# A change to a kernel

A Trainium2 kernel in raw Bass. Each change is traced through the code before it is run; then its result is given, and at the end why.

## The inputs

The reference program's inputs, by name, type and shape:

~~~text
x: float32 [64, 64, 16, 16]
L0_conv_gamma1: float32 [64]
L0_conv_beta1: float32 [64]
L0_conv_w1: float32 [64, 64, 3, 3]
L0_conv_gamma2: float32 [64]
L0_conv_beta2: float32 [64]
L0_conv_w2: float32 [64, 64, 3, 3]
L0_conv_pat: int32 [3, 3]
L0_ffn_router_w: float32 [8, 64]
L0_ffn_w1: float32 [8, 682, 64]
L0_ffn_w2: float32 [8, 64, 682]
L0_ffn_w3: float32 [8, 682, 64]
~~~

## The kernel

This version passes the check below. Parts that the changes do not touch are left out, as marked.

~~~python
from contextlib import ExitStack
import concourse.bass as bass
from concourse import mybir
ALU = mybir.AluOpType
ACT = mybir.ActivationFunctionType
AX = mybir.AxisListType
F32 = mybir.dt.float32
F32R = mybir.dt.float32r
BF16 = mybir.dt.bfloat16
I32 = mybir.dt.int32
ROUND = 1.5 * 2.0 ** 23
LEVELS = 15.0
NOT_CHOSEN = -1e30
def conv_moe_kernel(nc, x, gamma1, beta1, w1, gamma2, beta2, w2, pat, router_w, ew1, ew2, ew3, out):
    N, C, H, W = x.shape
    E, HID, _ = ew1.shape
    HW = H * W
    HALF = N // 2
    S = 512
    IMG = S // HW
    NS = HALF * HW // S
    G = S // 128
    GH = 2 * G
    NP = NS // 2
    GP = 2 * GH
    TOK = N * HW
    TAPS = 9
    ROW = C + 2
    T = 512
    TH = T // 2
    REG = TOK + T
    DUMMY = E * REG
    SNAPS = (4, 6, 8, 10, 12, 14, NS)
    FULL = [(2 * TOK * n // NS - E * (T - 1)) // T // 2 * 2 for n in SNAPS]
    AHEAD = SNAPS[0] + 2
    NF = FULL[-1]
    NH = ((2 * TOK - NF * T) // TH + E - 1 + 1) // 2 * 2
    NT = NF + NH // 2
    NPAD = E * (TH // 128)
    HT = HID // 128
    HR = HID - HT * 128
    KT = HT + 1
    WST = (2 * HT + 1) * 128
    LV = len(SNAPS)
    TAIL3 = 64
    assert NS == 16 and C == 64 and E == 8 and KT == 6 and HR <= 64 and NT % 2 == 0 and NPAD % 4 == 0
# ... lines 47 to 51 left out
    w2sc = nc.dram_tensor("expert_w2", [E * 128, KT * C], F32).ap()
    with ExitStack() as ctx:
        def sb(name, shape, dt=F32):
            return ctx.enter_context(nc.sbuf_tensor(name, shape, dt))
        def sem(name):
            return ctx.enter_context(nc.semaphore(name))
        bank = [ctx.enter_context(nc.psum_tensor(f"bank{i}", [128, 512], F32)) for i in range(8)]
# ... lines 59 to 63 left out
        before = sb("before", [128, 128], BF16)
        ident_bf = sb("ident_bf", [128, 128], BF16)
# ... lines 66 to 75 left out
        xb = sb("x_all", [128, NS * S])
        yb = sb("y_and_rows", [128, NS * GH * ROW])
        rows_all = yb[:, :].rearrange("p (s g r) -> p s g r", s=NS, g=GH)
        cb = sb("conv1_all", [128, NS * S])
        gb = sb("gamma_beta", [128, 4])
        bn = sb("bn_stats", [128, 2, NS, 6])
        mv = sb("bn_mean_var", [128, 2, 2])
        mv2 = sb("bn_moments", [128, 2, 2])
        bt = sb("bn_tmp", [128, 2, 4])
        aff = sb("bn_affine", [128, 2, 2])
        wc = sb("conv_w", [C, 2, C * TAPS])
        wmax = sb("conv_w_max", [C, 2])
# ... lines 88 to 95 stand in the diff
        qpad = [sb(f"quant_padded{u}", [128, IMG, H + 2, W + 2], BF16) for u in range(2)]
        sq = sb("squares", [128, 2, S])
        wide = sb("rstd_wide", [128, GP, C])
        st = sb("stats", [128, 4, GP])
        x1 = [sb(f"x1_{u}", [128, S]) for u in range(2)]
        rows = [sb(f"rows_now{u}", [128, GH * ROW]) for u in range(2)]
        slot_f = sb("slot_f", [128, 2, GP])
        slot_all = sb("slot_all", [128, NS, 2 * GH], I32)
        slot = [sb(f"slot_now{u}", [128, 2 * GH], I32) for u in range(2)]
# ... lines 105 to 109 left out
        lg = sb("logits", [128, NS, GH, E])
        top2 = sb("second_minus_first", [128, NS, GH])
# ... lines 112 to 115 left out
        mm = sb("route_pref", [128, GP])
# ... lines 117 to 120 left out
        bases = sb("base_by_pair", [128, NP, E])
        counts = sb("base_by_level", [128, LV, E])
        gate = sb("gates", [128, 2, NS, GH])
        gsum = sb("gate_sum", [128, NS, GH])
# ... lines 125 to 130 left out
        tmap = sb("tile_map", [1, 4, 128], I32)
        padf = sb("pad_slot_f", [128, TH // 128, E])
        padi = sb("pad_slot", [128, TH // 128, E], I32)
        pads = [sb(f"pad_now{u}", [128, 1], I32) for u in range(2)]
        wr = sb("w13_rows", [128, 2, HT, C])
        wt = sb("w13_tail", [128, C])
        wr2 = sb("w2_rows", [C, HID])
        wsp = sb("w13_split", [128, 2 * HT + 1, 2, C], F32R)
        wstk = sb("w13_stacked", [128, WST], F32R)
        w2s = sb("w2_stacked", [128, KT, C])
        wbuf = [[sb(f"w13_{u}", [128, WST], F32R)[:, :] for u in range(2)]]
        w2buf = [[sb(f"w2_{u}", [128, KT, C])[:, :, :] for u in range(2)]]
        wbuf.append([wsp[:, :, :, :].rearrange("p t d c -> p (t d c)"), wstk[:, :]])
        w2buf.append([yb[:, u * KT * C:(u + 1) * KT * C].rearrange("p (k c) -> p k c", k=KT) for u in range(2)])
        free = [0]
        def carve(*shape):
            n = 1
            for d in shape:
                n *= d
            v = cb[:, free[0]:free[0] + n]
            free[0] += n
            assert free[0] <= NS * S
            if len(shape) == 1:
                return v
            names = "abc"[:len(shape)]
            return v.rearrange(f"p ({' '.join(names)}) -> p {' '.join(names)}",
                               **{names[i]: shape[i] for i in range(1, len(shape))})
# ... lines 158 to 164 stand in the diff
        dest_all = sb("dest_all", [128, NT, 4], I32)
        destc = [sb(f"dest_now{u}", [128, 4], I32) for u in range(2)]
        xT = [[sb(f"xT_{p}_{u}", [128, T], F32R) for u in range(2)] for p in ("hi_lo", "lo_hi")]
        RING = 4
        yk = [[yb[:, (RING * k + v) * GP * C:(RING * k + v + 1) * GP * C] for v in range(RING)] for k in range(2)]
        x_in = [sem(f"x_in{u}") for u in range(2)]
        small_in = sem("small_in")
# ... lines 172 to 174 left out
        zero_p = sem("zeroed_pool")
# ... lines 176 to 183 left out
        y_rdy = sem("y_ready")
        x_res = sem("x_plus_y_done")
        staged = sem("rows_staged")
        th_rdy = sem("tanh_ready")
        wm_rdy = sem("wmax_ready")
        wmt_rdy = sem("wmax_turned")
# ... lines 190 to 196 stand in the diff
        agg_rdy = sem("moments_ready")
        pr_rdy = sem("moments_paired")
        bsd_rdy = sem("bn_sd_ready")
        bva_rdy = sem("bn_var_ready")
        aff_rdy = sem("affine_ready")
        y_cen = sem("centred_copied")
        q_rdy = sem("quant_affine_ready")
        qp_rdy = sem("quant_padded_ready")
        cv_rdy = sem("conv_ready")
        c1_rdy = sem("conv1_copied")
        x1_rdy = sem("x1_ready")
        x1_kept = sem("x1_kept")
        rT_rdy = sem("rows_turned")
        lg_rdy = sem("logits_ready")
# ... lines 211 to 217 left out
        rr_rdy = sem("router_rows_centred")
        rT2 = sem("router_turned")
# ... lines 220 to 239 left out
        xt_rdy = sem("xT_ready")
        xt_sb = sem("xT_copied")
# ... lines 242 to 244 left out
        mul_rdy = sem("hidden_ready")
        w2_rdy = sem("w2_done")
        y_sb = sem("y_copied")
        ro_rdy = sem("rows_out_ready")
        yr_sb = sem("y_rows_ready")
# ... lines 250 to 262 left out
        def stripe(t, s):
            return t[:, bass.ds(s * S, S)]
# ... lines 265 to 279 left out
        def pairs(eng, step):
            step(0, first=True)
            with eng.Fori(1, NP - 2) as p:
                step(p)
            step(NP - 2, last=2)
            step(NP - 1, last=1)
        def tiles(eng, tile):
            tile(0, 0, (0, 0, 0), first=True)
# ... lines 288 to 296 left out
            with eng.Fori(NF // 2, NT // 2 - 1) as pair_:
                j = 2 * pair_
                tile(j, 0, (1, 1, 1))
                tile(j + 1, 1, (1, 1, 1))
# ... lines 301 to 307 stand in the diff
            return bank[6 + b % 2]
        cen_ps, bc_ps, var_ps = [bank[0:2], bank[2:4]], bank[4:6], bank[6:8]
        wmt_ps, wma_ps = bank[5][0:2, 0:C], bank[5][0:C, C:C + 2]
        sqs = [sq[:, :, :], cb[:, 0:2 * S].rearrange("p (u n) -> p u n", u=2)]
        rT_ps, lg_ps, pos_ps = bank[2:4], bank[4][:, 0:GP * E], bank[5][:, 0:(GP + 1) * E]
        fin_ps = [bank[0:2], bank[2:4]]
        def gate_of(k, p):
            return gate[:, k, bass.ds(2 * p, 2), :].rearrange("p a g -> p (a g)").unsqueeze(2).broadcast_to([128, GP, C])
        NSMALL = 2 + 1 + 1
        block = ctx.enter_context(nc.Block())
        @block.sync
        def _(sp):
            for p in range(NP):
                if p >= 2:
                    sp.wait_ge(x_in[p % 2], 32 * (p // 2))
                for h in range(2):
                    sp.dma_start(xb[64 * h:64 * h + 64, 2 * S * p:2 * S * (p + 1)]
                                 .rearrange("c (i p) -> c i p", i=2 * IMG), xv[h, p]).then_inc(x_in[p % 2], 16)
# ... lines 326 to 332 stand in the diff
                    sp.dma_start(gb[64 * h:64 * h + 64, k:k + 1],
                                 v.rearrange("(c a) -> c a", a=1)).then_inc(gb_in, 16)
            sp.wait_ge(const_v, 1)
            sp.dma_start(xs[DUMMY:DUMMY + TH, :].rearrange("(p g) c -> p g c", g=2),
                         pad_rows[:]).then_inc(dummy_out, 16)
            sp.wait_ge(w_zero, 1)
            def weights_in(e):
                for k, w in enumerate((ew1, ew3)):
                    we = w.rearrange("e h c -> e (h c)")
                    sp.dma_start(wr[:, k, :, :].rearrange("p t c -> p (t c)"),
                                 we[bass.ds(e, 1), 0:HT * 128 * C].rearrange("a (p n) -> (a p) n", p=128)
                                 ).then_inc(w_in, 16)
                    sp.dma_start(wt[TAIL3 * k:TAIL3 * k + HR, :],
                                 we[bass.ds(e, 1), HT * 128 * C:HID * C].rearrange("a (p n) -> (a p) n", p=HR)
                                 ).then_inc(w_in, 16)
            def weights2_in(e):
                sp.dma_start(wr2[:], ew2[bass.ds(e, 1), :, :].rearrange("a c h -> (a c) h")).then_inc(w2_in, 16)
            def weights_out(e):
                sp.dma_start(wsc[bass.ds(e * 128, 128), :], wstk[:].bitcast(F32)).then_inc(w_out, 16)
                sp.dma_start(w2sc[bass.ds(e * 128, 128), :], w2s[:].rearrange("p k c -> p (k c)")).then_inc(w_out, 16)
            weights_in(0)
            weights2_in(0)
            with sp.Fori(0, E - 1) as e:
                sp.wait_ge(ws_rdy, 2 * e + 2)
                weights_in(e + 1)
                sp.wait_ge(wt_sb, 4 * e + 4)
                weights2_in(e + 1)
                weights_out(e)
            sp.wait_ge(wt_sb, 4 * E)
            weights_out(E - 1)
            sp.wait_ge(dummy_out, 16)
            sp.wait_ge(tmap_rdy, 1)
            sp.wait_ge(w_out, 32 * E)
            def scattered(stripes):
                for u in range(2):
                    sp.wait_ge(scat[u], 16 * 2 * GH * (stripes // 2))
            def load_rows(j, u, two=0):
                sp.wait_ge(split_rdy, j + 1)
                n = T >> two
                for i in range(1 + two):
                    at = tmap[0:1, two, bass.ds(2 * j - 2 * NF + i if two else j, 1)]
                    src = sp.value_load(at, min_val=0, max_val=DUMMY if two else DUMMY - T)
                    sp.dma_start(xrow[u][:, 2 * i:2 * i + n // 128, :],
                                 xs[bass.ds(src, n), :].rearrange("(p g) c -> p g c", g=n // 128)
                                 ).then_inc(xr_in[i][u], 16)
            def load_weights(j, u, two=0, first=False):
                for i in range(1 + two):
                    at = tmap[0:1, 2 + two, bass.ds(2 * j - 2 * NF + i if two else j, 1)]
                    exp = sp.value_load(at, min_val=0, max_val=(E - 1) * 128)
                    if not first and i == 0:
                        sp.wait_ge(h1_rdy, KT * j - KT)
                    sp.dma_start(wbuf[i][u].bitcast(F32), wsc[bass.ds(exp, 128), :]).then_inc(wt_in[i][u], 16)
                    if not first and i == 0:
                        sp.wait_ge(w2_rdy, KT // 2 * j - KT // 2 + 2)
                    sp.dma_start(w2buf[i][u].rearrange("p k c -> p (k c)"), w2sc[bass.ds(exp, 128), :]
                                 ).then_inc(wt_in[i][u], 16)
            scattered(SNAPS[0])
            for u in range(2):
                load_rows(u, u)
                load_weights(u, u, first=True)
            for u in range(2):
                load_rows(2 + u, u)
            for level in range(LV):
                if level:
                    scattered(SNAPS[level])
                with sp.Fori(FULL[level - 1] // 2 - 1 if level else 1, FULL[level] // 2 - 1) as pair_:
# ... lines 399 to 402 left out
            sp.wait_ge(tmap_rdy, 2)
            for u in range(2):
                sp.wait_ge(pad_out[u], 16 * NPAD // 2)
            for u in range(2):
                load_weights(NF - 2 + u, u)
                load_rows(NF + u, u, two=1)
            with sp.Fori(NF // 2, NT // 2 - 1) as pair_:
                j = 2 * pair_
                for u in range(2):
                    load_weights(j + u, u, two=1)
                    load_rows(j + u + 2, u, two=1)
            for u in range(2):
                load_weights(NT - 2 + u, u, two=1)
            for u in range(2):
                sp.wait_ge(y_out[u], 64 * (NT // 2))
            def results(p, v):
                sp.wait_ge(fin_rdy, 2 * p + 2)
                for k in range(2):
                    sp.dma_start(yk[k][v].rearrange("q (i n) -> q i n", i=2),
                                 yout[bass.ds(p * 4 * S + k * TOK, 4 * S), :]
                                 .rearrange("(i q g) c -> q i (g c)", i=2, g=GH)).then_inc(yk_in[v], 16)
            with sp.Fori(0, NP // RING) as turn:
                for v in range(RING):
                    results(RING * turn + v, v)
            sp.wait_ge(o_out, 32 * NP)
        @block.gpsimd
        def _(pool):
            def made(ins, n=[0]):
                n[0] += 1
                ins.then_inc(p_step, 1)
                pool.wait_ge(p_step, n[0])
            made(nc.gpsimd.memset(ident[:], 0.0))
            made(nc.gpsimd.affine_select(out=ident[:], in_=ident[:], compare_op=ALU.not_equal, fill=1.0,
                                         base=0, pattern=[[-1, 128]], channel_multiplier=1))
            made(nc.gpsimd.tensor_copy(ident_bf[:], ident[:]))
            made(nc.gpsimd.memset(before[:], 1.0))
            made(nc.gpsimd.affine_select(out=before[:], in_=before[:], compare_op=ALU.is_gt, fill=0.0,
                                         base=0, pattern=[[1, 128]], channel_multiplier=-1))
            iota = lambda t, pattern, base, cm: made(nc.gpsimd.iota(t, pattern=pattern, base=base,
# ... lines 442 to 446 left out
            iota(pad_off[:], [[128, TH // 128], [0, E]], 0, 1)
            iota(token0[:], [[2 * S, 2], [1, GH]], 0, GH)
            made(nc.gpsimd.memset(ones_bf[:], 1.0))
            pool.sem_inc(const_p, 1)
# ... lines 451 to 457 stand in the diff
                wait_apart(pool, slot_rdy, s + 1)
                if not isinstance(s, int) or s >= 2:
                    wait_apart(pool, scat[u], (s - u) * 128)
                nc.gpsimd.tensor_copy(rows[u][:], rows_all[:, bass.ds(s, 1)].rearrange("p a g r -> p (a g r)"))
# ... lines 462 to 479 left out
            def scatter_y(j, u):
                wait_apart(pool, yr_sb, j + 3)
# ... lines 482 to 499 left out
            late = NS - AHEAD
# ... lines 501 to 525 left out
            with pool.Fori(0, NP // RING) as turn:
# ... lines 527 to 529 left out
        def _(act):
# ... lines 531 to 533 left out
            act.wait_ge(small_in, 16 * NSMALL)
            nc.scalar.activation(wc[:], wc[:], ACT.Tanh).then_inc(th_rdy, 1)
            def square(p):
                v = p % 2
                for u in range(2):
# ... lines 539 to 543 left out
                    nc.scalar.activation(stripe(yb, s), cen_ps[v][u][:], ACT.Copy).then_inc(y_cen, 1)
# ... lines 545 to 547 left out
            def levels(n):
                if n == 0:
                    act.wait_ge(wrec_rdy, 1)
                    for k in range(2):
                        ins = nc.scalar.activation(wc[:, k, :], wc[:, k, :], ACT.Copy, bias=0.5, scale=wrec[:, k:k + 1])
                elif n == 1:
                    act.wait_ge(wq_rdy, 1)
                    ins = nc.scalar.activation(wc[:], wc[:], ACT.Copy, bias=ROUND, scale=LEVELS)
# ... lines 556 to 577 stand in the diff
                                     bias=aff[:, l, 1:2], scale=aff[:, l, 0:1]).then_inc(q_rdy, 1)
            def keep_conv1(s, u):
                act.wait_ge(cv_rdy, s + 3)
                nc.scalar.activation(stripe(cb, s), conv_ps[u][:], ACT.Copy).then_inc(c1_rdy, 1)
            act.wait_ge(bva_rdy, 1)
            nc.scalar.activation(bt[:, 0, 1:2], bt[:, 0, 0:1], ACT.Sqrt).then_inc(bsd_rdy, 1)
            act.wait_ge(aff_rdy, 1)
            pipelined(act, lambda s, u: affine(0, s, u), keep_conv1, NS)
            act.wait_ge(bva_rdy, 2)
            nc.scalar.activation(bt[:, 1, 1:2], bt[:, 1, 0:1], ACT.Sqrt).then_inc(bsd_rdy, 1)
            act.wait_ge(aff_rdy, 2)
            def squares(p):
                for u in range(2):
                    s = 2 * p + u
                    act.wait_ge(x1_rdy, s + 3)
                    nc.scalar.activation(stripe(xb, s), x1[u][:], ACT.Copy).then_inc(x1_kept, 1)
# ... lines 594 to 596 left out
            def route(p, first=False, last=0):
                act.wait_ge(rsd_rdy, 2 * p + 1)
                nc.scalar.activation(st[:, 1, :], st[:, 0, :], ACT.Sqrt).then_inc(rsd_rdy, 1)
                if not last:
                    for u in range(2):
                        affine(1, 2 * p + 4 + u, u)
                if not first:
                    wait_apart(act, w_out, 32 * p)
                for b in range(3):
                    n = min(512, WST - 512 * b)
                    act.wait_ge(wt_ps, 4 * p + b + 1)
                    nc.scalar.activation(wstk[:, 512 * b:512 * b + n], w_bank(b)[:, 0:n],
                                         ACT.Copy).then_inc(wt_sb, 1)
                act.wait_ge(wt_ps, 4 * p + 4)
                nc.scalar.activation(w2s[:, 0:HT, :].rearrange("p k c -> p (k c)"), w_bank(3)[:, 0:HT * C],
                                     ACT.Copy)
                nc.scalar.activation(w2s[0:HR, HT, :], w_bank(3)[0:HR, HT * C:KT * C],
                                     ACT.Copy).then_inc(wt_sb, 1)
                if last != 1:
# ... lines 616 to 620 left out
            act.wait_ge(ex_go, 1)
            nc.scalar.activation(lg[:], lg[:], ACT.Exp).then_inc(ex_rdy, 1)
            nc.scalar.activation(top2[:], top2[:], ACT.Exp).then_inc(ex_rdy, 1)
            nc.scalar.activation(silu_first[:], half_col[:, 0:1], ACT.Silu)
            def silu(j, k):
# ... lines 626 to 638 stand in the diff
                nc.scalar.activation(ysb[u], y_ps[:], ACT.Copy).then_inc(y_sb, 1)
# ... lines 640 to 659 stand in the diff
                act.wait_ge(o_rdy, 2 * p + 6)
                for h in range(2):
                    act.dma_start(outv[h, bass.ds(p, 1)].rearrange("a c i p -> (a c) i p"),
                                  xb[64 * h:64 * h + 64, bass.ds(2 * S * p, 2 * S)]
                                  .rearrange("c (i p) -> c i p", i=2 * IMG)).then_inc(o_out, 16)
            with act.Fori(0, NP) as p:
                store(p)
        @block.vector
        def _(dve):
# ... lines 669 to 688 left out
            for s_ in (qp_rdy, x1_rdy, split_rdy, yr_sb):
                dve.sem_inc(s_, 2)
            dve.sem_inc(mul_rdy, 3)
            for s_ in (rn_rdy, ch_rdy, y_rdy):
# ... lines 693 to 713 left out
            V.tensor_reduce(wmax[:], wc[:], AX.X, ALU.max, apply_absolute_value=True).then_inc(wm_rdy, 1)
# ... lines 715 to 720 left out
            V.tensor_copy(wmax_spread[:], wmax_row[:].broadcast_to([2, C])).then_inc(wmr_rdy, 1)
# ... lines 722 to 733 left out
            def spread(p):
# ... lines 735 to 738 left out
                V.tensor_copy(wide[:], st[:, 2, :].unsqueeze(2).broadcast_to([128, GP, C])).then_inc(rstd_rdy, 1)
                c.end()
            def norm(p, u):
                s = 2 * p + u
                dve.wait_ge(bc_rdy, s + 3)
                dve.wait_ge(y_cen, s + 1)
                V.tensor_tensor(stripe(yb, s), stripe(yb, s), bc_ps[u][:], ALU.mult).then_inc(y_rdy, 1)
            def stats0(p):
                for u in range(2):
                    s = 2 * p + u
                    dve.wait_ge(y_rdy, s + 2)
                    V.bn_stats(bn[:, 0, s, :], stripe(yb, s))
            variance(0)
            dve.wait_ge(wma_rdy, 1)
            one(V.tensor_scalar(wrec[:], wma_ps, 2.0, None, ALU.mult))
            V.reciprocal(wrec[:], wrec[:]).then_inc(wrec_rdy, 1)
            spread(0)
            for p in range(1, NP):
                variance(p)
                norm(p - 1, 0)
                spread(p)
                norm(p - 1, 1)
                stats0(p - 1)
# ... lines 762 to 777 stand in the diff
            def batch_norm(l, of):
                one(V.bn_aggr(mv[:, l, :], bn[:, l].rearrange("p s n -> p (s n)")))
                V.tensor_copy(mv2[:, l, 0:1], mv[:, l, 0:1])
                V.scalar_tensor_tensor(mv2[:, l, 1:2], mv[:, l, 0:1], mv[:, l, 0:1], mv[:, l, 1:2],
# ... lines 782 to 785 left out
                one(V.tensor_copy(mv[:, l, :], bank[6][:, 0:2]))
# ... lines 787 to 795 left out
                one(V.tensor_scalar(t[:, 2:3], t[:, 2:3], gb[:, 2 * l:2 * l + 1], LEVELS * of, ALU.mult, ALU.mult))
                V.tensor_copy(aff[:, l, 0:1], t[:, 2:3])
                one(V.tensor_tensor(t[:, 3:4], mean, t[:, 2:3], ALU.mult))
                V.scalar_tensor_tensor(aff[:, l, 1:2], gb[:, 2 * l + 1:2 * l + 2], LEVELS, t[:, 3:4],
                                       ALU.mult, ALU.subtract).then_inc(aff_rdy, 1)
            q_chain = chain("vector_quant")
            def quant_round(l, s, u):
                dve.wait_ge(q_rdy, s + l * NS + 1)
                V.tensor_scalar(qt[u][:], qt[u][:], LEVELS, ROUND, ALU.min, ALU.add).then_inc(q_chain.sem, 1)
            def quant_pad(l, s, u):
                dve.wait_ge(q_chain.sem, s + l * NS + 1)
                dve.wait_ge(cv_rdy, s + l * NS + 1)
# ... lines 808 to 814 left out
            def stats1(s, u):
                dve.wait_ge(c1_rdy, s + 3)
                c = b_chain.begin(s, 1)
                c(V.bn_stats(bn[:, 1, bass.ds(s, 1), :].rearrange("p a n -> p (a n)"), stripe(cb, s)))
# ... lines 819 to 821 left out
            pipelined(dve, lambda s, u: quantise(0, s, u),
                      lambda s, u: None if isinstance(s, int) and s == 0 else stats1(s - 1, 1 - u), NS)
            stats1(NS - 1, 1)
            batch_norm(1, 1.0 / (LEVELS * LEVELS))
            r_chain = chain("vector_route")
            def add_conv(p, u):
                s = 2 * p + u
                dve.wait_ge(cv_rdy, s + NS + 3)
                dve.wait_ge(x_res, NS)
                dve.wait_ge(x1_kept, s + 1)
                dve.wait_ge(lg_rdy, p + 1)
                V.scalar_tensor_tensor(x1[u][:], conv_ps[u][:], 1.0 / (LEVELS * LEVELS), stripe(xb, s),
# ... lines 834 to 837 left out
            def route(p, first=False, last=0):
                c = r_chain.begin(p, 21)
                wideof = lambda a, n: a.unsqueeze(2).broadcast_to([128, a.shape[1], n])
# ... lines 841 to 843 left out
                def high():
                    dve.wait_ge(w_in, 64 * p + 64)
                    V.tensor_copy(wsp[:, 0:2 * HT, 0, :], wr_)
                    V.tensor_copy(wsp[:, 2 * HT, 0, :], wt[:]).then_inc(ws_rdy, 1)
                def low(n):
                    def work():
                        dve.wait_ge(ws_rdy, 2 * p + 1)
                        a = slice(4 * n, min(4 * n + 4, 2 * HT))
                        ins = V.tensor_tensor(wsp[:, a, 1, :], wr_[:, a], wsp[:, a, 0, :].bitcast(F32), ALU.subtract)
                        if 4 * n + 4 >= 2 * HT:
                            V.tensor_tensor(wsp[:, 2 * HT, 1, :], wt[:], wsp[:, 2 * HT, 0, :].bitcast(F32), ALU.subtract
                                            ).then_inc(ws_rdy, 1)
                    return work
                def norm_rows(u):
                    def work():
                        rows_s = rows_all[:, bass.ds(2 * p + u, 1)].rearrange("p a g r -> p (a g) r")
                        ins = V.tensor_tensor(rows_s[:, :, 0:C], rT_ps[u][:].rearrange("p (g c) -> p g c", c=C),
# ... lines 861 to 864 left out
                next_conv = [lambda u=u: add_conv(p + 1, u) if last != 1 else None for u in range(2)]
                quant = [lambda f=f, u=u: f(1, 2 * p + 4 + u, u) if not last else None
                         for f in (quant_round, quant_pad) for u in range(2)]
                assert 2 * HT <= 12
# ... lines 869 to 881 left out
                c(V.tensor_reduce(mm[:], rb[:], AX.X, ALU.max), next_conv[1])
                c(V.tensor_tensor(oh[:, 0], rb[:], wideof(mm[:], E), ALU.is_equal),
                  lambda: V.tensor_copy(rows_p[:, :, C + 1], mm[:]))
# ... lines 885 to 889 left out
                c(V.tensor_reduce(mm[:], rb[:], AX.X, ALU.max))
                c(V.tensor_tensor(oh[:, 1], rb[:], wideof(mm[:], E), ALU.is_equal))
# ... lines 892 to 895 left out
                c(V.tensor_tensor(pos[:], pos_ps.rearrange("p (g e) -> p g e", e=E),
                                  base[:].unsqueeze(1).broadcast_to([128, GP + 1, E]), ALU.add))
                c(V.tensor_tensor(rk[:], oh[:], pos[:, 0:GP, :].unsqueeze(1).broadcast_to([128, 2, GP, E]), ALU.mult),
# ... lines 899 to 911 left out
            V.memset(mm[:], 0.0).then_inc(ex_go, 1)
# ... lines 913 to 921 left out
            one(V.tensor_scalar(tmp, cnt, -(T / 2 - 0.5), 1.0 / T, ALU.add, ALU.mult))
# ... lines 923 to 937 left out
            def place(a_, in_t, less_, n_of, start, rows_, reg, exps, col):
# ... lines 939 to 941 left out
                one(V.scalar_tensor_tensor(a_, a_, float(rows_), start, ALU.mult, ALU.add))
# ... lines 943 to 949 left out
            one(V.tensor_scalar(begin, begin, float(T), None, ALU.mult))
            place(flat(a), flat(in_), flat(tmp), flat(tiles_of), flat(begin), T, flat(region[:]),
                  flat(expert_no[:]), 0)
            V.tensor_copy(twide[:, 0, :], tcol[:, 2:3].broadcast_to([128, 128])).then_inc(map_rdy, 1)
            dve.wait_ge(mapT_rdy, 1)
            V.tensor_scalar(expert_of[:, 0, :], bank[5][:, 128:256], -1.0, float(E), ALU.mult, ALU.add)
            V.tensor_copy(tmap[:, 0, :], bank[5][0:1, 0:128])
            V.tensor_scalar(tmap[:, 2, :], bank[5][0:1, 128:256], 128.0, None, ALU.mult).then_inc(tmap_rdy, 1)
            rest, first, nh, ah, inh, less = (th[:, k] for k in range(6))
            one(V.tensor_scalar(first, tmp[:, LV - 1, :], float(NF), 0.0, ALU.add, ALU.max))
            one(V.tensor_tensor(first, first, tiles_of[:, LV - 1, :], ALU.min))
            one(V.scalar_tensor_tensor(first, first, float(T), begin[:, LV - 1, :], ALU.mult, ALU.add))
            one(V.tensor_tensor(rest, cnt[:, LV - 1, :], first, ALU.subtract))
# ... lines 963 to 965 left out
            place(ah, inh, less, nh, first, TH, region[:, 0, :], expert_no[:, 0, :], 1)
            one(V.tensor_scalar(tcol[:, 4:5], tcol[:, 4:5], -float(DUMMY), float(DUMMY), ALU.mult, ALU.add))
            V.tensor_tensor(tcol[:, 1:2], tcol[:, 1:2], tcol[:, 4:5], ALU.add)
            V.tensor_copy(twide[:, 1, :], tcol[:, 3:4].broadcast_to([128, 128])).then_inc(map_rdy, 1)
            dve.wait_ge(mapT_rdy, 2)
            V.tensor_scalar(expert_of[:, 1, :], bank[5][:, 384:512], -1.0, float(E), ALU.mult, ALU.add)
            V.tensor_copy(tmap[:, 1, :], bank[5][0:1, 256:384])
            V.tensor_scalar(tmap[:, 3, :], bank[5][0:1, 384:512], 128.0, None, ALU.mult).then_inc(tmap_rdy, 1)
            d_chain = chain("vector_split")
            def split(j, u, two=0):
                c = d_chain.begin(j, 2)
                dve.wait_ge(xr_in[0][u], (j - u) * 8 + 16)
                if two:
                    dve.wait_ge(xr_in[1][u], (j - NF - u) * 8 + 16)
                if not isinstance(j, int) or j >= 2:
                    dve.wait_ge(xt_rdy, j - 1)
                xr = xrow[u][:, :, 0:C]
                n = 4 >> two
                for i in range(1 + two):
                    at = bass.ds(2 * j - 2 * NF + i if two else j, 1)
                    ins = V.tensor_scalar(second[u][:, n * i:n * i + n], xrow[u][:, n * i:n * i + n, C + 1],
                                          expert_of[:, two, at], float(TOK), ALU.not_equal, ALU.mult)
# ... lines 988 to 993 left out
            def hidden(j, u, k):
                n = KT * j + k
                m = 128 if k < HT else HR
                dve.wait_ge(silu_rdy, n + 1)
                if k < HT:
                    dve.wait_ge(h3_rdy, HT * j + k + 1)
# ... lines 1000 to 1007 stand in the diff
                    dve.wait_ge(y_out[u], (j - u) * 32)
                V.tensor_copy(destc[u][:], dest_all[:, bass.ds(j, 1), :].rearrange("p a g -> p (a g)"))
# ... lines 1010 to 1028 stand in the diff
            dve.wait_ge(ex_rdy, 2)
            one(V.tensor_reduce(gsum[:], lg[:], AX.X, ALU.add))
            one(V.reciprocal(g0, gsum[:]))
            one(V.tensor_tensor(g1, top2[:], g0, ALU.mult))
            one(V.scalar_tensor_tensor(gsum[:], g0, 1e-9, g1, ALU.add, ALU.add))
            one(V.reciprocal(gsum[:], gsum[:]))
            for k in range(2):
                ins = V.tensor_tensor(gate[:, k], gate[:, k], gsum[:], ALU.mult)
# ... lines 1037 to 1042 left out
            def add(p, v):
                for u in range(2):
                    s = 2 * p + u
                    dve.wait_ge(fin_rdy, s + 9)
                    V.tensor_tensor(stripe(xb, s), stripe(xb, s), fin_ps[v % 2][u][:], ALU.add).then_inc(o_rdy, 1)
# ... lines 1048 to 1051 left out
            with dve.Fori(0, NP // RING) as turn:
# ... lines 1053 to 1059 left out
        def _(pe):
            mm = nc.tensor.matmul
            pe.sem_inc(fin_rdy, 8)
            for s_ in (bc_rdy, cv_rdy, w2_rdy, ro_rdy):
# ... lines 1064 to 1068 left out
            def centred(p):
                for u in range(2):
# ... lines 1071 to 1074 left out
                    mm(cen_ps[p % 2][u][:], centre[:], stripe(xb, s), start=True, stop=True).then_inc(cen_rdy, 1)
            def var(p):
                pe.wait_ge(sq_rdy, 2 * p + 2)
                for g in range(2 * G):
                    ins = mm(var_ps[p % 2][:, 2 * g:2 * g + 2],
# ... lines 1080 to 1082 left out
            def spread(p):
                pe.wait_ge(rstd_rdy, p + 1)
                for u in range(2):
                    if p >= 1:
                        pe.wait_ge(y_rdy, 2 * p + u)
                    for g in range(G):
                        ins = nc.tensor.transpose(bc_ps[u][:, 128 * g:128 * g + 128],
                                                  wide[:].rearrange("p g c -> p (g c)")[:, S * u + 128 * g:S * u + 128 * g + 128],
                                                  ident[:])
                    ins.then_inc(bc_rdy, 1)
            centred(0)
            centred(1)
            pe.wait_ge(wm_rdy, 1)
            mm(wmt_ps, wmax[:], ident[0:C, 0:C], start=True, stop=True).then_inc(wmt_rdy, 1)
# ... lines 1097 to 1116 stand in the diff
            def pair_up(l):
                pe.wait_ge(agg_rdy, l + 1)
                mm(bank[6][:, 0:2], pair[:], mv2[:, l, :], start=True, stop=True).then_inc(pr_rdy, 1)
            def conv(l, s, u):
                pe.wait_ge(qp_rdy, s + l * NS + 3)
                if l == 0:
                    pe.wait_ge(c1_rdy, s + 1)
                else:
                    pe.wait_ge(x1_rdy, s + 1)
                for t in range(TAPS):
                    ky, kx = divmod(t, 3)
                    ins = mm(conv_ps[u][:], wblk[:, l, t, :], qpad[u][:, :, ky:ky + H, kx:kx + W],
                             start=t == 0, stop=t == TAPS - 1)
                ins.then_inc(cv_rdy, 1)
            pair_up(0)
            pipelined(pe, lambda s, u: conv(0, s, u), lambda s, u: None, NS)
            pair_up(1)
            pe.wait_ge(rwt_rdy, 1)
            def turn_rows(p):
                pe.wait_ge(rn_rdy, p + 1)
                for u in range(2):
                    pe.wait_ge(x1_rdy, 2 * p + u + 3)
                    for g in range(G):
                        ins = mm(rT_ps[u][:, 128 * g:128 * g + 128], x1[u][:, 128 * g:128 * g + 128],
                                 centre[:], start=True, stop=True)
                    ins.then_inc(rT_rdy, 1)
                for u in range(2):
                    for g in range(G):
                        ins = mm(lg_ps[:, 16 * (G * u + g):16 * (G * u + g) + 16], x1[u][:, 128 * g:128 * g + 128],
# ... lines 1146 to 1150 left out
            def stack_weights(p):
                pe.wait_ge(ws_rdy, 2 * p + 2)
                for b in range(3):
                    if b == 2:
                        pe.wait_ge(wt_sb, 4 * p + 1)
                    for t in range(4 * b, min(4 * b + 4, 2 * HT + 1)):
# ... lines 1157 to 1161 left out
                w2v = wr2[:, 0:HT * 128].rearrange("c (p t) -> c t p", t=HT)
                for t in range(HT):
                    nc.tensor.transpose(w_bank(3)[:, C * t:C * t + C], w2v[:, t, :], ident[0:C, 0:C])
                nc.tensor.transpose(w_bank(3)[0:HR, C * HT:C * KT], wr2[:, HT * 128:HID],
                                    ident[0:C, 0:C]).then_inc(wt_ps, 1)
            def route(p, first=False, last=0):
                stack_weights(p)
                if last != 1:
                    turn_rows(p + 1)
                pe.wait_ge(ch_rdy, p + 2)
                mm(pos_ps, before[:], chosen[:].rearrange("p g e -> p (g e)"), start=True, stop=False)
                for g in range(GP):
                    n = GP - g
                    ins = mm(pos_ps[:, E * (g + 1):E * (GP + 1)].rearrange("p (g e) -> p g e", e=E), ones_bf[:],
                             chosen[:, g, :].unsqueeze(1).broadcast_to([128, n, E]), start=False, stop=g == GP - 1)
                ins.then_inc(pos_rdy, 1)
                if not last:
# ... lines 1179 to 1183 left out
            for i in range(2):
                pe.wait_ge(map_rdy, i + 1)
                mm(bank[5][0:1, 256 * i:256 * i + 128], tcol[:, i:i + 1], ident[:], start=True, stop=True)
                mm(bank[5][:, 256 * i + 128:256 * i + 256], twide[:, i, :], ident[:], start=True, stop=True
                   ).then_inc(mapT_rdy, 1)
# ... lines 1189 to 1195 stand in the diff
                ins.then_inc(xt_rdy, 1)
            def up(j, u, k, two=0):
                n = KT * j + k
                if k == 0:
                    pe.wait_ge(wt_in[0][u], (j - u) * 16 + 32)
                    if two:
                        pe.wait_ge(wt_in[1][u], (j - NF - u) * 16 + 32)
                    pe.wait_ge(xt_sb, j + 1)
                pe.wait_ge(mul_rdy, n + 1)
                if k < HT:
                    parts = ((h1_ps, k, h1_rdy), (h3_ps, HT + k, h3_rdy))
                else:
                    parts = ((h1_ps, 2 * HT, h1_rdy),)
                for ps, c, rdy in parts:
                    for i in range(1 + two):
                        rows_ = slice(TH * i, TH * i + (T >> two))
                        for p in range(2):
                            ins = mm(ps[k % 3][:, rows_], wbuf[i][u][:, 128 * c:128 * c + 128], xT[p][u][:, rows_],
                                     start=p == 0, stop=p == 1)
                    ins.then_inc(rdy, 1)
            def down(j, u, k, two=0):
                if k == 0:
                    pe.wait_ge(y_sb, j + 1)
                wait_apart(pe, mul_rdy, KT * j + k + 5)
# ... lines 1220 to 1234 stand in the diff
                    ins = nc.tensor.transpose(turn_ps[:, 128 * g:128 * g + 128], ysb[u][:, 128 * g:128 * g + 128],
# ... lines 1236 to 1258 stand in the diff
                pe.wait_ge(g1_rdy, p + 1)
                pe.wait_ge(o_rdy, 2 * p + 2)
                for u in range(2):
                    for g in range(G):
# ... lines 1263 to 1265 left out
            with pe.Fori(0, NP // RING) as turn_:
# ... lines 1267 to 1286 left out
~~~

## The check

Each version is built for the chip and then run in the instruction-level simulator with its race detector on. The run must end, and the outputs must be finite and agree with the reference within bounds. A version can fail by a data race, a semaphore race, a deadlock, NaN or inf, wrong values, a read of memory that it has not written, or a refusal by the build. The simulator fills memory that was never written with NaN and refuses most reads of bytes that still belong to an earlier tile. The race detector takes semaphore waits and drains, with what follows from them, as order. Queue order serves between TensorE's matmuls and transposes, except in the row-tile case below; on another engine it does not order a compute instruction's write after an earlier compute instruction's read, whatever the distance. It also counts as data races, when nothing orders them, two engines on one PSUM bank and 32-partition quadrant, reads included; two matmuls from different row tiles of one tiling mode into one bank and quadrant; and two Pool instructions in which different Q7 cores both read or both write the same 16 partitions, the cores being counted from each operand's start partition. A wait on an engine's compute instruction covers its earlier compute instructions. Most reads of SBUF or PSUM bytes last written under another tensor's name are refused, padding included.

## Change 1, to the kernel above

~~~diff
--- before.py
+++ after.py
@@ -88,8 +88,8 @@
         wmax_row = sb("conv_w_max_row", [2, 1])
         wmax_spread = sb("conv_w_max_spread", [2, C])
         wrec = sb("conv_w_rec", [C, 2])
-        patf = sb("pat_f", [128, TAPS])
-        pati = sb("pat_i", [128, TAPS], I32)
+        patf = sb("pat_f", [C, TAPS])
+        pati = sb("pat_i", [C, TAPS], I32)
         wdup = sb("conv_w_dup", [C, 2, TAPS, 2, C], BF16)
         wblk = sb("conv_w_blocks", [128, 2, TAPS, 128], BF16)
         qt = [sb(f"quant_tmp{u}", [128, S]) for u in range(2)]
@@ -158,7 +158,7 @@
         xrow = [carve(4, ROW) for u in range(2)]
         hl = [carve(4, 2, C) for u in range(2)]
         sbuf = [carve(T) for u in range(3)]
-        hbuf = [carve(T) for u in range(4)]
+        hbuf = [carve(T) for k in range(HT)] + [wide[:].rearrange("p g c -> p (g c)")[:, 0:T]]
         second = [carve(4) for u in range(2)]
         ysb = [carve(T) for u in range(2)]
         yrow = [carve(4, C) for u in range(2)]
@@ -190,7 +190,7 @@
         wmr_rdy = sem("wmax_row_ready")
         wma_rdy = sem("wmax_all_ready")
         wrec_rdy = sem("wmax_reciprocal_ready")
-        pat_rdy = sem("pat_ready")
+        wmask_rdy = sem("conv_w_masked")
         wq_rdy = sem("conv_w_levels")
         wT_rdy = sem("conv_w_turned")
         wb_rdy = sem("conv_w_blocks_ready")
@@ -301,7 +301,7 @@
             tile(NT - 2, 0, (1, 1, 1), last=2)
             tile(NT - 1, 1, (1, 1, 1), last=1)
         conv_ps = [bank[0], bank[1]]
-        w_bf = bank[6][:, :].bitcast(BF16)
+        w_bf = [bank[6 + k][:, 128:512].bitcast(BF16)[:, 0:TAPS * C] for k in range(2)]
         h1_ps, h3_ps, y_ps = bank[0:3], bank[3:6], bank[6]
         turn_ps = bank[7]
         def w_bank(b):
@@ -326,7 +326,7 @@
                 if p == 1:
                     for k, w in enumerate((w1, w2)):
                         sp.dma_start(wc[:, k, :], w.rearrange("o i a b -> o (i a b)")).then_inc(small_in, 16)
-                    sp.dma_start(pati[:], pat.rearrange("a b -> (a b)").partition_broadcast(128)).then_inc(small_in, 16)
+                    sp.dma_start(pati[:], pat.rearrange("a b -> (a b)").partition_broadcast(C)).then_inc(small_in, 16)
                     sp.dma_start(rw[:], router_w).then_inc(small_in, 16)
             for k, v in enumerate((gamma1, beta1, gamma2, beta2)):
                 for h in range(2):
@@ -451,7 +451,13 @@
             for t in (chosen, rwt, wblk, *qpad):
                 ins = nc.gpsimd.memset(t[:], 0.0)
             ins.then_inc(zero_p, 1)
-            pool.wait_ge(y_rdy, NS + 1)
+            pool.wait_ge(small_in, 16 * NSMALL)
+            made(nc.gpsimd.tensor_copy(patf[:], pati[:]))
+            pool.wait_ge(wq_rdy, 4)
+            wv = wc[:].rearrange("o k (i t) -> o (k i) t", t=TAPS)
+            nc.gpsimd.tensor_tensor(wv, wv, patf[:].unsqueeze(1).broadcast_to([C, 2 * C, TAPS]),
+                                    ALU.mult).then_inc(wmask_rdy, 1)
+            pool.wait_ge(aff_rdy, 1)
             with pool.Fori(0, NS) as s:
                 nc.gpsimd.tensor_tensor(stripe(xb, s), stripe(xb, s), stripe(yb, s), ALU.add).then_inc(x_res, 1)
             def stage(s, u):
@@ -556,22 +562,32 @@
                 elif n == 2:
                     act.wait_ge(wq_rdy, 2)
                     ins = nc.scalar.activation(wc[:], wc[:], ACT.Copy, bias=-ROUND)
+                elif n == 3:
+                    act.wait_ge(wq_rdy, 3)
+                    ins = nc.scalar.activation(wc[:], wc[:], ACT.Copy, bias=-LEVELS, scale=2.0)
                 else:
-                    act.wait_ge(wq_rdy, 3)
-                    for k in range(2):
-                        for d in range(2):
-                            ins = nc.scalar.activation(wdup[:, k, :, d, :],
-                                                       wc[:, k, :].rearrange("o (i t) -> o t i", t=TAPS),
-                                                       ACT.Copy, bias=-LEVELS, scale=2.0)
+                    k = n - 4
+                    act.wait_ge(wmask_rdy, 1)
+                    for d in range(2):
+                        ins = nc.scalar.activation(wdup[:, k, :, d, :],
+                                                   wc[:, k, :].rearrange("o (i t) -> o t i", t=TAPS), ACT.Copy)
                 ins.then_inc(wq_rdy, 1)
+            def blocks(k):
+                act.wait_ge(wT_rdy, k + 1)
+                turned = w_bf[k].rearrange("p (t c) -> p t c", t=TAPS)
+                nc.scalar.activation(wblk[0:64, k, :, 0:64], turned[0:64], ACT.Copy)
+                nc.scalar.activation(wblk[64:128, k, :, 64:128], turned[64:128], ACT.Copy).then_inc(wb_rdy, 1)
             square(0)
             square(1)
             for p in range(NP):
                 sd(p)
                 if p + 2 < NP:
                     square(p + 2)
-                if p < 4:
+                if p < 6:
                     levels(p)
+            act.wait_ge(zero_p, 1)
+            blocks(0)
+            blocks(1)
             def affine(l, s, u):
                 act.wait_ge(qp_rdy, s + l * NS + 1)
                 nc.scalar.activation(qt[u][:], stripe(cb if l else yb, s), ACT.Relu,
@@ -626,13 +642,11 @@
                 m = 128 if k < HT else HR
                 act.wait_ge(h1_rdy, KT * j + k + 1)
                 nc.scalar.activation(sbuf[k % 3][0:m, :], h1_ps[k % 3][0:m, :], ACT.Silu).then_inc(silu_rdy, 1)
-            def copy_xT(j, u, part):
-                if part == 0:
-                    act.wait_ge(xt_rdy, j + 1)
-                    nc.scalar.activation(xT[0][u][:], turn_ps[:], ACT.Copy)
-                    nc.scalar.activation(xT[1][u][0:C, :], turn_ps[C:2 * C, :], ACT.Copy)
-                else:
-                    nc.scalar.activation(xT[1][u][C:2 * C, :], turn_ps[0:C, :], ACT.Copy).then_inc(xt_sb, 1)
+            def copy_xT(j, u):
+                act.wait_ge(xt_rdy, j + 1)
+                nc.scalar.activation(xT[0][u][:], turn_ps[:], ACT.Copy)
+                nc.scalar.activation(xT[1][u][0:C, :], turn_ps[C:2 * C, :], ACT.Copy)
+                nc.scalar.activation(xT[1][u][C:2 * C, :], turn_ps[0:C, :], ACT.Copy).then_inc(xt_sb, 1)
             def copy_y(j, u):
                 act.wait_ge(w2_rdy, KT // 2 * j + KT // 2 + 2)
                 act.wait_ge(ro_rdy, j + 1)
@@ -640,20 +654,11 @@
             def tile(j, u, two, first=False, last=0):
                 if not first:
                     copy_y(j - 1, 1 - u)
-                if last != 1:
-                    copy_xT(j + 1, 1 - u, 0)
-                silu(j, 2)
-                if last != 1:
-                    copy_xT(j + 1, 1 - u, 1)
-                for k in range(3, KT):
+                for k in range(KT):
                     silu(j, k)
                 if last != 1:
-                    silu(j + 1, 0)
-                    silu(j + 1, 1)
-            copy_xT(0, 0, 0)
-            copy_xT(0, 0, 1)
-            silu(0, 0)
-            silu(0, 1)
+                    copy_xT(j + 1, 1 - u)
+            copy_xT(0, 0)
             tiles(act, tile)
             copy_y(NT - 1, 1)
             def store(p):
@@ -762,16 +767,8 @@
             norm(NP - 1, 0)
             norm(NP - 1, 1)
             stats0(NP - 1)
-            V.tensor_copy(patf[:], pati[:]).then_inc(pat_rdy, 1)
+            V.memset(hbuf[HT], 0.0)
             dve.wait_ge(zero_p, 1)
-            for k in range(2):
-                dve.wait_ge(wT_rdy, k + 1)
-                turned = w_bf[:, 0:TAPS * C].rearrange("p (t c) -> p t c", t=TAPS)
-                masked = lambda h: V.tensor_tensor(wblk[h:h + C, k, :, h:h + C], turned[h:h + C],
-                                                   patf[h:h + C].unsqueeze(2).broadcast_to([C, TAPS, C]), ALU.mult)
-                dve.wait_ge(pat_rdy, 1)
-                masked(0)
-                masked(C).then_inc(wb_rdy, 1)
             dve.wait_ge(rT2, 1)
             V.tensor_copy(rwt[0:64, 0:E], bank[7][0:64, 0:E])
             V.tensor_copy(rwt[64:128, E:2 * E], bank[7][64:128, 0:E]).then_inc(rwt_rdy, 1)
@@ -1000,8 +997,8 @@
                     h3 = h3_ps[k % 3][:]
                 else:
                     h3 = h1_ps[k % 3][TAIL3:TAIL3 + HR, :]
-                dve.wait_ge(w2_rdy, KT // 2 * j + k // 2 + 1)
-                V.tensor_tensor(hbuf[(2 * u + k) % 4][0:m, :], sbuf[k % 3][0:m, :], h3, ALU.mult).then_inc(mul_rdy, 1)
+                dve.wait_ge(w2_rdy, KT // 2 * j + k // 2)
+                V.tensor_tensor(hbuf[k][0:m, :], sbuf[k % 3][0:m, :], h3, ALU.mult).then_inc(mul_rdy, 1)
             def rows_out(j, u):
                 dve.wait_ge(ro_rdy, j + 3)
                 if not isinstance(j, int) or j >= 2:
@@ -1010,19 +1007,14 @@
                 V.tensor_reduce(yrow[u], turn_ps[:].rearrange("p (g h c) -> p g c h", g=4, h=2), AX.X, ALU.add
                                 ).then_inc(yr_sb, 1)
             def tile(j, u, two, first=False, last=0):
+                for k in range(KT):
+                    hidden(j, u, k)
+                    if k == 1 and not first:
+                        rows_out(j - 1, 1 - u)
                 if not last:
                     split(j + 2, u, two[2])
-                for k in range(2, KT):
-                    hidden(j, u, k)
-                    if k == 4 and not first:
-                        rows_out(j - 1, 1 - u)
-                if last != 1:
-                    hidden(j + 1, 1 - u, 0)
-                    hidden(j + 1, 1 - u, 1)
             split(0, 0)
             split(1, 1)
-            hidden(0, 0, 0)
-            hidden(0, 0, 1)
             tiles(dve, tile)
             rows_out(NT - 1, 1)
             g0, g1 = gate[:, 0], gate[:, 1]
@@ -1097,20 +1089,20 @@
             var(0)
             pe.wait_ge(wmr_rdy, 1)
             mm(wma_ps, wmax_spread[:], ident[0:2, 0:2], start=True, stop=True).then_inc(wma_rdy, 1)
+            def turn_conv_weights(k):
+                pe.wait_ge(wq_rdy, k + 5)
+                for t in range(TAPS):
+                    ins = nc.tensor.transpose(w_bf[k][:, C * t:C * t + C],
+                                              wdup[:, k, t, :, :].rearrange("o d i -> o (d i)"), ident_bf[0:C, 0:C])
+                ins.then_inc(wT_rdy, 1)
             for p in range(NP):
                 if p + 2 < NP:
                     centred(p + 2)
                 if p + 1 < NP:
                     var(p + 1)
                 spread(p)
-            pe.wait_ge(wq_rdy, 4)
-            for k in range(2):
-                if k:
-                    pe.wait_ge(wb_rdy, k)
-                for t in range(TAPS):
-                    ins = nc.tensor.transpose(w_bf[:, C * t:C * t + C],
-                                              wdup[:, k, t, :, :].rearrange("o d i -> o (d i)"), ident_bf[0:C, 0:C])
-                ins.then_inc(wT_rdy, 1)
+                if p >= NP - 2:
+                    turn_conv_weights(p - NP + 2)
             pe.wait_ge(rr_rdy, 1)
             nc.tensor.transpose(bank[7][:, 0:E], rwc[:].rearrange("e d c -> e (d c)"), ident[0:E, 0:E]).then_inc(rT2, 1)
             pe.wait_ge(wb_rdy, 2)
@@ -1189,7 +1181,7 @@
             def turn(j, u, first=False):
                 pe.wait_ge(split_rdy, j + 3)
                 if not first:
-                    pe.wait_ge(yr_sb, j)
+                    pe.wait_ge(yr_sb, j + 1)
                 for g in range(4):
                     ins = nc.tensor.transpose(turn_ps[:, 128 * g:128 * g + 128],
                                               hl[u][:, g, :, :].rearrange("p d c -> p (d c)"), ident[:])
@@ -1220,15 +1212,14 @@
                 for e in range(1 + two):
                     rows_ = slice(TH * e, TH * e + (T >> two))
                     for i in range(k, k + 2):
-                        m = 128 if i < HT else HR
                         h = 64 * (i % 2)
-                        ins = mm(y_ps[h:h + 64, rows_], w2buf[e][u][0:m, i, :], hbuf[(2 * u + i) % 4][0:m, rows_],
+                        ins = mm(y_ps[h:h + 64, rows_], w2buf[e][u][:, i, :], hbuf[i][:, rows_],
                                  start=i < 2 and e == 0, stop=i >= KT - 2 and e == two)
                 ins.then_inc(w2_rdy, 1)
             def rows_out(j, u, last=False):
                 pe.wait_ge(y_sb, j + 2)
                 if not last:
-                    pe.wait_ge(xt_sb, j + 3)
+                    pe.wait_ge(xt_sb, j + 2)
                 else:
                     pe.wait_ge(yr_sb, j + 2)
                 for g in range(4):
@@ -1236,23 +1227,15 @@
                                               ident[:])
                 ins.then_inc(ro_rdy, 1)
             def tile(j, u, two, first=False, last=0):
+                for k in range(KT):
+                    up(j, u, k, two[0])
+                    if k == 2 and not first:
+                        rows_out(j - 1, 1 - u)
                 if last != 1:
                     turn(j + 1, 1 - u, first)
-                up(j, u, 2, two[0])
-                up(j, u, 3, two[0])
-                down(j, u, 0, two[0])
-                up(j, u, 4, two[0])
-                if not first:
-                    rows_out(j - 1, 1 - u, last == 1)
-                up(j, u, 5, two[0])
-                down(j, u, 2, two[0])
-                if last != 1:
-                    up(j + 1, 1 - u, 0, two[1])
-                    up(j + 1, 1 - u, 1, two[1])
-                down(j, u, 4, two[0])
+                for k in range(0, KT, 2):
+                    down(j, u, k, two[0])
             turn(0, 0, True)
-            up(0, 0, 0)
-            up(0, 0, 1)
             tiles(pe, tile)
             rows_out(NT - 1, 1, True)
             def turn_back(p, v):
~~~

### Trace

1. Diff in order.
 - `patf`, `pati` shrink to C partitions.
 - `hbuf` becomes five carved buffers plus a view of `wide`.
 - `pat_rdy` becomes `wmask_rdy`.
 - `w_bf` becomes two views, in banks 6 and 7, fp32 columns 128 to 511.
 - The `pati` broadcast goes to C rows.
 - Pool copies `patf`, masks `wc`, and then waits `aff_rdy` where it waited `y_rdy`.
 - ACT `levels` gains stages 3 to 5, and `blocks(k)` fills `wblk` from `w_bf[k]`.
 - ACT `copy_xT` and `tile` are reordered.
 - DVE drops the masking loop and gains `V.memset(hbuf[HT], 0.0)`.
 - DVE `hidden`, `tile` and the PE `w2buf`/`hbuf` operands change.
 - PE turns the conv weights at p = 6 and 7.
 - PE `turn`, `rows_out` and `tile` waits and order change.

2. Pattern path. `pati[:]` and `patf[:]` have 64 partitions, and so has `wc`. Pool waits `small_in` 64 (NSMALL = 4) and copies. It then waits `wq_rdy` 4, which stages 0 to 3 supply, and multiplies in SBUF, legal for Pool. Stages 4 and 5 wait `wmask_rdy` 1 and write `wdup`. Is masking before the transpose equal to masking after? The mask depends on the tap only, so it is. ACT stages 4 and 5 run at p = 4 and 5, and Pool's mask needs nothing from them, so no cycle forms.

3. `x_res` on Pool. The wait is now `aff_rdy` 1, which DVE reaches after `stats0(NP - 1)` and `batch_norm(0)`, so all of `yb` is normalised. PE read `xb` in `centred` before that. Closed.

4. `hbuf` space. G = 4, GH = 8, GP = 16. Carved elements: 528 + 1024 + 1536 + 2560 + 8 + 1024 + 512 = 7192, under 8192. `wide` is 1024 elements, and the view takes 512. The memset follows `norm(NP - 1, 1)`, whose `bc_rdy` wait for s = 15 is 18. With the head start of 2 (inferred from `s + 3`; the increment's line is left out) PE's last read of `wide` is finished. No printed later line writes `wide`.

5. Full-row `down`. For i = 5 it reads rows HR to 127 of `w2buf`, which come from `w2s[:]` through `w2sc`. Those `w2s` rows are not written by the printed copies. `sp.wait_ge(w_zero, 1)` suggests a zeroing, but its target is left out, so this stays an open doubt. The matching `hbuf[5]` rows are zero by step 4, which helps only if the weights are finite.

6. Expert pipeline counts.
 - `hidden(j, k)` overwrites `hbuf[k]`, last read by `down(j - 1)` number k//2, completion 3(j - 1) + k//2 + 1. With the head start of 2 that is 3j + k//2, exactly the new wait.
 - In tile j PE calls `turn(j + 1)`, which waits `yr_sb` j + 2. The head start of 2 plus `rows_out` 0 to j - 1 gives j + 2, so bank 7 has been read.
 - `rows_out(j - 1)` waits `xt_sb` j + 1, the copy of turn j.
 - j = 0: `up(0,0,0)` needs `xt_sb` 1 from `copy_xT(0, 0)`. `mul_rdy` starts at 3, so k = 0, 1, 2 go ahead.
 - `down(j, 0)` waits `mul_rdy` 6j + 5, which is 6j + 2 products.
 - At the tail `turn` is skipped and the last `rows_out` waits `yr_sb` NT + 1, which `rows_out(NT - 2)` supplies.
 No cycle appears.

7. The new `w_bf` views. 384 fp32 columns are 768 BF16 elements and 576 are used, starting at byte 512, aligned. `turn_conv_weights(0)` runs at p = 6 into bank 6 after `spread(6)`, so after `rstd_rdy` 7; DVE has then finished variance 6, the last user of bank 6. `turn_conv_weights(1)` at p = 7 writes bank 7 after `rstd_rdy` 8, and variance 7 is done. Entering the banks is ordered.

8. Who next touches bank 7? ACT `blocks(1)` waits `wT_rdy` 2 and reads `turned[0:64]` and `turned[64:128]` from bank 7, all four quadrants. It then raises `wb_rdy` to 2. Immediately after the transposes that raised `wT_rdy` to 2, PE runs `pe.wait_ge(rr_rdy, 1)` and `nc.tensor.transpose(bank[7][:, 0:E], rwc...)`. The line `pe.wait_ge(wb_rdy, 2)` stands after that transpose. Does anything order the ACT read before the PE write?

9. `rr_rdy` means the router rows are centred. Its increment is in left-out lines. Could it depend on `blocks(1)`? Only `wb_rdy` reports those reads early, and the only printed early wait on it is PE's, after the transpose. ACT's code from `blocks(1)` to `affine` and its next instructions is printed and does not raise `rr_rdy`. DVE's stretch from `stats0(NP - 1)` through the memset to `dve.wait_ge(rT2, 1)` is printed too and neither waits `wb_rdy` nor raises `rr_rdy`, so a DVE producer lies earlier. Pool's printed stretch after its zeroing does not either. The order is therefore missing: `wT_rdy` 2 releases ACT while PE goes on to write the same bank.

10. Disjoint columns do not help. PE writes columns 0 to 7 and ACT reads columns from 128. The Trainium skill's PSUM page says a collision goes by bank and 32-partition quadrant, whatever the address, and reads count. Both accesses cover partitions 0 to 127. Before the change the weights lived in bank 6 alone, so this router transpose in bank 7 met nobody.

11. A second instance: DVE waits `rT2` 1 and copies `bank[7][0:64, 0:E]` and `bank[7][64:128, 0:E]` into `rwt`. Nothing orders that with ACT's `blocks(1)` reads of bank 7, and `blocks(0)` plus four Copy activations make ACT likely to be late. Bank 6 is safe: `pair_up(0)` follows `wb_rdy` 2.

12. Ranking. The unordered bank 7 pair is early, between the batch-norm front and the first convolution, and holds on every schedule in the detector's terms. The doubt of step 5 about rows of `w2s` would appear only later. Slot counts and liveness closed. The forecast is a PSUM bank conflict between PE's router transpose (and DVE's copy out) and ACT's read in `blocks(1)`.

Verdict before the run: it fails with a data race (chance of passing: 6 in 100).

### Result

The version failed with a data race.

~~~text
PsumBankConflict: PSUM bank conflict (core 0): Activation READ(bank7) and the earlier PE WRITE(bank7) both use PSUM bank 7, partitions 0-31, and nothing orders them: the earlier instruction is PE instruction #165 and engine Activation is only synchronized with PE instructions through #164.
Prior Instruction I-5351 :  PE Matmult wait:S[router_rows_centred]>=1 out=[dt.float32@bank7_set:[[512, 128], [1, 8]]] in=[dt.float32@ident_set:[[128, 8], [1, 8]], dt.float32@router_centred_set:[[128, 8], [1, 128]]] start_tensor_calc=True stop_tensor_calc=True is_transpose=True tile_size=(32, 128) tile_position=(0, 0)  update:S[router_turned]++1
Current Instruction I-2603 : ACT Activation wait:S[conv_w_turned]>=2 out=[dt.bfloat16@conv_w_blocks_set+1152:[[2304, 64], [128, 9], [1, 64]]] in=[dt.bfloat16@bank7_set+256:[[1024, 64], [1, 576]], 0, 1, 0] func=ActivationFunctionType.Copy 
~~~

## Trying a fix

Steps 8 to 11 found it. ACT I-2603 is the first read of `blocks(1)`, released by `conv_w_turned` 2; PE I-5351 (#165) is the `rwc` transpose, ordered by no wait on `wb_rdy`. That wait must precede the transpose, which also orders DVE's copy through `rT2`.

~~~diff
--- before.py
+++ after.py
@@ -1104,7 +1104,7 @@
                 if p >= NP - 2:
                     turn_conv_weights(p - NP + 2)
+            pe.wait_ge(wb_rdy, 2)
             pe.wait_ge(rr_rdy, 1)
             nc.tensor.transpose(bank[7][:, 0:E], rwc[:].rearrange("e d c -> e (d c)"), ident[0:E, 0:E]).then_inc(rT2, 1)
-            pe.wait_ge(wb_rdy, 2)
             def pair_up(l):
                 pe.wait_ge(agg_rdy, l + 1)
~~~

`wb_rdy` 2 comes from ACT's last read of bank 7, so the transpose and, after `rT2`, DVE's copies follow it. ACT needs only `zero_p` and `wT_rdy` in `blocks`, neither waiting for `rT2`, so no cycle forms. Counts and space stay as they were. The remaining risk is a hidden later fault: unwritten rows of `w2s`, or a left-out use of `wide` that spoils the zeros. The tile counts of step 6 hold, so passing is more likely than not. Chance of passing: 77 in 100.

The patched version failed with a data race.

~~~text
RaceCondition: Single-core race (core 0)
READ(bn_stats) without proper synchronization with prior op WRITE(bn_stats) which is DVE instruction #114, but this READ is only synchronized with DVE instructions through #113.
Prior Instruction I-3463 : DVE BNStats wait:S[y_ready]>=16 out=[dt.float32@bn_stats_set+84:[[192, 128], [1, 6]]] in=[dt.float32@y_and_rows_set+7168:[[8448, 128], [1, 512]]] 
Current Instruction I-3472 : DVE BNStatsAggregate wait:S[gamma_beta_in]>=128 out=[dt.float32@bn_mean_var_set:[[4, 128], [1, 2]]] in=[dt.float32@bn_stats_set:[[192, 128], [1, 96]]]  update:S[vector_straight]++1
~~~

### A second try, on top of the first

The first fault is gone and another one that it hid now shows. I-3463 writes `bn` at element 84 = 14 * 6, so it is the `V.bn_stats` of s = 14 in `stats0(NP - 1)`, DVE #114. I-3472 is the `bn_aggr` of `batch_norm(0)`. DVE is known only through #113, likely `norm(NP - 1, 1)`, whose `y_rdy` the s = 15 statistics wait for. Neither statistics write raises a semaphore that DVE awaits. Before, the `patf` copy after them raised `pat_rdy` and DVE waited for it, which covered both writes; the change removed that pair. A wait on a later DVE instruction is needed. `rwt_rdy` is already raised by the last `rwt` copy, after both statistics and the memset, so waiting for it needs no new semaphore.

~~~diff
--- before.py
+++ after.py
@@ -773,4 +773,5 @@
             V.tensor_copy(rwt[0:64, 0:E], bank[7][0:64, 0:E])
             V.tensor_copy(rwt[64:128, E:2 * E], bank[7][64:128, 0:E]).then_inc(rwt_rdy, 1)
+            dve.wait_ge(rwt_rdy, 1)
             def batch_norm(l, of):
                 one(V.bn_aggr(mv[:, l, :], bn[:, l].rearrange("p s n -> p (s n)")))
~~~

The wait covers every earlier DVE instruction, so the statistics of s = 14 and 15 and the memset of `hbuf[HT]` are finished before `bn_aggr`. DVE raises the semaphore itself just before, so no cycle can form. It relies on `rwt_rdy` starting at 0, as PE's wait for 1 suggests. The expert phase has not been reached in a reported fault, so unwritten `w2s` rows, a left-out use of `wide` or another order lost by the rearranged tiles may still show. Chance of passing: 77 in 100.

The patched version passed the check.

The run confirms both repairs together in the simulator; the patched version was not run on a chip. The last patch cures the `bn` fault, though it also holds `bn_aggr` behind the memset and the `rwt` copies. "A wait on a later DVE instruction is needed" is false: a semaphore on the last `V.bn_stats` itself would serve. A zero start of `rwt_rdy` rests on left-out lines.

## Why change 1 failed

Two rules decide the case. For PSUM, the check's text and the Trainium skill's PSUM page go by bank and 32-partition quadrant, reads included. Before the change the conv weights used bank 6 alone, so the router transpose in bank 7 needed no order with them. The PSUM page reports TensorE writes overlapping ScalarE reads as raising `PSUM_COLLISION`, with mostly wrong read data, so on a chip the conv weights could be read wrong when the two overlap (not run).

For `bn_stats`, the check takes semaphore waits and drains as order, and DVE's program order alone does not make a read follow an earlier write. The waits on `zero_p` and `rT2` concern Pool and PE and did not cover the last statistics. The Trainium skill's VectorE page says likewise that the DRAIN after each operation does not make a same-engine read-after-write safe. That page also reports that one intervening VectorE operation removed the stale read it measured. Here the memset and the two `rwt` copies stand between the last statistics and `bn_aggr`, so a chip may never have met this second fault, and the last patch may change only what the check sees.

The trace in hindsight. Steps 8 to 10 decided the first failure, with the reported pair and the right rule. Step 9 rested partly on left-out lines for the producer of `rr_rdy`.

Step 4 is false in "No printed later line writes `wide`": `hidden` with k = HT writes rows 0 to HR - 1 of that view through `hbuf[k][0:m, :]`. The zero rows from HR on survive.

Step 11 is false in "`blocks(0)` plus four Copy activations": `blocks(0)` and `blocks(1)` together make four.

Step 1 is false in "gains stages 3 to 5": stage 3 existed as the old `else` branch and is rewritten, so only stages 4 and 5 are new.

The trace did not list the wait on `pat_rdy` that left with the masking block, so it missed the `bn` race that the second run reported. Step 11's DVE copy against ACT is ordered in the patched version. Its pass settles step 5's doubt in the simulator only, and bears out the no-cycle claims of steps 2 and 6.

To carry over. When a PSUM view moves to another bank, check that something orders its accesses with those of every other engine in the same bank and 32-partition quadrant, even at disjoint columns. When a block is removed, check which earlier instructions its waits had covered, those of the same engine included.
